# A change to a kernel

A Trainium2 kernel in raw Bass. Each change is traced through the code before it is run; then its result is given, and at the end why.

## The inputs

From the reference program:

~~~python
kernel_name = 'mk_xattn_ffn_d4_seqx_r8_2c4082'
~~~

The reference program's inputs, by name, type and shape:

~~~text
x: float32 [16, 128, 128]
ctx_768: float32 [16, 77, 96]
mask_BxS2_bf1: bool [16, 77]
L0_xattn_Wq: float32 [128, 1024]
L0_xattn_Wkv: float32 [96, 2048]
L0_xattn_Wproj: float32 [1024, 128]
L0_xattn_bproj: float32 [128]
L0_ffn_w_router: float32 [128, 8]
L0_ffn_b_router: float32 [8]
L0_ffn_w1: float32 [8, 128, 512]
L0_ffn_b1: float32 [8, 512]
L0_ffn_w2: float32 [8, 512, 128]
L0_ffn_b2: float32 [8, 128]
L1_xattn_Wq: float32 [128, 1024]
L1_xattn_Wk: float32 [96, 1024]
L1_xattn_Wv: float32 [96, 1024]
L1_xattn_Wo: float32 [1024, 128]
L1_xattn_bo: float32 [128]
L1_ffn_w_gate: int32 [384, 128]
L1_ffn_w_up: int32 [384, 128]
L1_ffn_w_down: int32 [128, 384]
L2_xattn_Wq: float32 [128, 128]
L2_xattn_bq: float32 [128]
L2_xattn_Wkv: float32 [256, 96]
L2_xattn_bkv: float32 [256]
L2_xattn_Wo: float32 [128, 128]
L2_xattn_bo: float32 [128]
L2_ffn_shared_w1: float32 [512, 128]
L2_ffn_shared_w2: float32 [128, 512]
L2_ffn_experts_w1: float32 [8, 512, 128]
L2_ffn_experts_w2: float32 [8, 128, 512]
L2_ffn_gate_w: float32 [8, 128]
L3_xattn_Wq: float32 [128, 128]
L3_xattn_Wk: float32 [96, 128]
L3_xattn_Wv: float32 [96, 128]
L3_xattn_Wo: float32 [128, 128]
L3_ffn_Wg_DN: float32 [128, 8]
L3_ffn_Wl1_ND2H: float32 [8, 128, 512]
L3_ffn_Wl2_NHD: float32 [8, 256, 128]
~~~

## The kernel

This version passes the check below. Parts that the changes do not touch are left out, as marked.

~~~python
import concourse.bass as bass
from concourse import mybir
from contextlib import ExitStack
F32 = mybir.dt.float32
I32 = mybir.dt.int32
U32 = mybir.dt.uint32
U8 = mybir.dt.uint8
ACT = mybir.ActivationFunctionType
ALU = mybir.AluOpType
AX = mybir.AxisListType
ds = bass.ds
P = 128
NB = 16
D = 128
NK = 77
C = 96
H = 16
UH = 4
NU = H // UH
UNITS = NB * NU
UW = UH * NK
KW = H * NK
# ... lines 23 to 33 left out
TILES3 = (NT + (E - 1) * (P - 1)) // P
TILES3 += TILES3 % 2
F0 = 512
F1 = 384
F2 = 512
# ... lines 39 to 59 stand in the diff
def spread(ap, dim, n):
    shape = list(ap.shape)
    assert shape[dim] == 1
    shape[dim] = n
    return ap.broadcast_to(shape)
class Attention:
    def __init__(self, n, wide, scale, bias, mask, wide_n=None, nar_n=None):
# ... lines 67 to 69 left out
        self.x_out = None
# ... lines 71 to 77 left out
class MlpRun:
    def __init__(self, tiles, width, gated, w1, w2, R):
        self.tiles, self.width, self.gated = tiles, width, gated
        self.w1, self.w2, self.R = w1, w2, R
        self.at = self.gates0 = self.rows0 = self.stored0 = 0
# ... lines 83 to 86 left out
class Chain:
    def __init__(self, eng, sem):
        self.eng, self.sem, self.base, self.n = eng, sem, 0, 0
    def link(self, ins):
        ins.then_inc(self.sem, 1)
        self.n += 1
        self.eng.wait_ge(self.sem, self.base + self.n)
    def enter(self, it, steps):
        self.before, self.steps = self.base + self.n, steps
        self.resume(it)
    def resume(self, it):
        self.base, self.n = self.before + it * self.steps, 0
    def leave(self, count):
        assert self.n == self.steps, (self.n, self.steps)
        self.base, self.n = self.before + count * self.steps, 0
class Turns:
    def __init__(self, eng, filled, emptied, banks):
        self.eng, self.filled, self.emptied, self.banks, self.n = eng, filled, emptied, banks, 0
    def bank(self):
        return self.banks[self.n % len(self.banks)]
    def claim(self):
        if self.n >= len(self.banks):
            self.eng.wait_ge(self.emptied, self.n - len(self.banks) + 1)
        return self.bank()
    def fill(self, ins):
        ins.then_inc(self.filled, 1)
        self.n += 1
    def take(self):
        self.eng.wait_ge(self.filled, self.n + 1)
        return self.bank()
# ... lines 117 to 121 left out
def build(nc, A, out, last_layer=8):
    ctx = ExitStack()
    with ctx:
        def sb(name, shape, dt=F32):
            return ctx.enter_context(nc.sbuf_tensor(name, shape, dt))
        def sem(name):
            return ctx.enter_context(nc.semaphore(name))
        psum = ctx.enter_context(nc.psum_tensor("psum", [P, 8 * 512], F32))
        bank = [psum[:, i * 512:(i + 1) * 512] for i in range(8)]
        S_BANK, PT_BANK = bank[0:2], bank[2:4]
        O_BANK, V_BANK, TR_BANK, Y_BANK = bank[4], bank[5], bank[6], bank[7]
        ident = sb("ident", [P, P])
        earlier = sb("earlier", [P, P])
# ... lines 135 to 141 stand in the diff
        steps128 = sb("steps128", [P, E, NB])
        trash = sb("trash", [P, 2, NB])
        X = sb("X", [P, NT])
        XN = sb("XN", [P, NT])
        CT = sb("CT", [C + 1, KW])
        R1 = sb("R1", [P, NB * KW])
        RP = sb("RP", [P, 3840])
        RV = sb("RV", [P, 2 * H * OB])
        RM = sb("RM", [P, H * D])
        RA = sb("RA", [P, 3296])
        RH = sb("RH", [P, 3072])
        RW = sb("RW", [P, 2304])
        wv = sb("wv", [C, H * 64])
# ... lines 155 to 158 left out
        nwo = [sb(f"nwo{i}", [P, D]) for i in range(2)]
# ... lines 160 to 164 left out
        mask8 = sb("mask8", [P, KW], U8)
# ... lines 166 to 187 left out
        rc = {n: sb(f"rc_{n}", [P, NB]) for n in
              "best1 best2 first1 first2 place1 place2 keep1 keep2 gate1 gate2 sum inv diff".split()}
        to_row = [sb(f"to_row{k}", [P, NB], U32) for k in range(2)]
        from_row = [sb(f"from_row{k}", [P, NB], U32) for k in range(2)]
        ec = {n: sb(f"ec_{n}", [P, E]) for n in "count tiles end end2 start".split()}
# ... lines 193 to 197 left out
        T_all = R1
# ... lines 199 to 203 left out
        kbd = [RP[:, i * QW:(i + 1) * QW] for i in range(KBD_RING)]
        vw = [RV[0:NK, i * H * OB:(i + 1) * H * OB].rearrange("k (h e) -> k h e", h=H) for i in range(2)]
        v_keys = [R[0:NK, 0:NB * D].rearrange("k (h b e) -> k h b e", h=H, b=NB) for R in (RH, RV)]
        MT = RM[0:C, :].rearrange("c (h d) -> c h d", h=H)
        kT_all = RM[:, 0:KW]
        ctx_nat = R1[0:NK, 0:NB * C].rearrange("k (b c) -> k b c", b=NB)
        def ra(at, n):
            return RA[:, at:at + n]
        Z = [ra(i * UW, UW) for i in range(2)]
        PR = [ra(2 * UW + i * UW, UW) for i in range(2)]
        PT = [RA[0:NK, 4 * UW + i * 512:4 * UW + (i + 1) * 512].rearrange("k (h q) -> k h q", h=UH) for i in range(2)]
        ON = [ra(4 * UW + 1024 + i * 256, 256) for i in range(2)]
        OT = [ra(4 * UW + 1536 + i * 256, 256).rearrange("p (j q) -> p j q", j=2) for i in range(2)]
        ZN = [ra(i * KW, KW) for i in range(2)]
# ... lines 218 to 225 stand in the diff
        hT0 = [RH[:, i * 1280:(i + 1) * 1280].rearrange("p (f t) -> p f t", f=4) for i in range(2)]
        o0 = [RA[:, i * 384:(i + 1) * 384].rearrange("p (r d) -> p r d", r=3) for i in range(2)]
        b2_rows = RA[:, 768:768 + E * D]
        w1n = RW[:, 0:1152]
        wg1, wu1 = RW[:, 1152:1152 + F1], RW[:, 1152 + F1:1152 + 2 * F1]
        wd1 = RW[:, 1920:2304].rearrange("p (j d) -> p j d", j=3)
        notmask = RW[:, 0:KW]
        hid = [RH[:, i * 512:(i + 1) * 512] for i in range(2)]
        gate = [RH[:, 1024 + i * 384:1024 + (i + 1) * 384] for i in range(2)]
        hidT = [RH[:, 1792 + i * 512:1792 + (i + 1) * 512].rearrange("p (j t) -> p j t", j=4) for i in range(2)]
# ... lines 236 to 238 left out
        shT = [R[:, 0:2048].rearrange("p (f t) -> p f t", f=4) for R in (RP, RH)]
        sh_gate = [RH[:, 2048 + i * 512:2048 + (i + 1) * 512] for i in range(2)]
        w1_2 = R1[:, 0:9 * 512]
        w2_2 = R1[:, 9 * 512:18 * 512]
        nat2 = [R1[:, (18 + i) * 512:(19 + i) * 512] for i in range(4)]
        w1_3 = R1[:, 22 * 512:30 * 512]
        w2_3 = R1[:, 30 * 512:34 * 512]
        rows_d = [nc.dram_tensor(f"rows{i}", [n + (2 * NT if i == 0 else 0), D], F32, kind="Internal")
                  for i, n in enumerate((CAP_ROWS, TILES2 * P, TILES3 * P))]
        outs_d = [nc.dram_tensor(f"outs{i}", [n, D], F32, kind="Internal")
                  for i, n in enumerate((CAP_ROWS, TILES2 * P, TILES3 * P))]
# ... lines 250 to 256 left out
        for n in ("x ctx wqk0 wvo0 wqk1 wvo1 narrow2 narrow3 rowsof misc b2 mlp1 mlp3").split():
# ... lines 258 to 264 left out
        notmask_ready = sem("notmask_ready")
        v_rowed = sem("v_rowed")
        n_kbd, n_vbd = sem("n_kbd"), sem("n_vbd")
        n_xn, n_xT_psum, n_xT = sem("n_xn"), sem("n_xT_psum"), sem("n_xT")
# ... lines 269 to 275 stand in the diff
        o_psum, on_ready = sem("o_psum"), sem("on_ready")
        oT_psum, oT_ready, y_psum = sem("oT_psum"), sem("oT_ready"), sem("y_psum")
        x_done = [sem(f"x_done{i}") for i in range(4)]
        stats_ready = sem("stats_ready")
# ... lines 280 to 291 left out
        sh_psum, sh_gated, sh_ready, so_psum, shared_done = (sem(n) for n in
                                                             "sh_psum sh_gated sh_ready so_psum shared_done".split())
# ... lines 294 to 304 left out
        for L in ATT:
# ... lines 306 to 315 left out
        for R in RT:
# ... lines 317 to 331 left out
        RO3.at = TILES2
# ... lines 333 to 355 left out
        def _(sp):
# ... lines 357 to 429 left out
            if last_layer >= 5:
                sp.wait_ge(emptied, STAGE_END["kv2"])
                for h, k0, k1, c, p0 in PIECES:
                    sp.dma_start(v_rows[p0:p0 + k1 - k0, c, :, :], v_keys[0][k0:k1, h, :, :]).then_inc(v_rowed, 16)
# ... lines 434 to 448 left out
            def load_rows(r):
                R = r.R
                sp.wait_ge(scattered, R.scatter0 + 16 * NB * R.k)
                def one(it, s):
                    if r.at or not isinstance(it, int):
                        sp.wait_ge(mT_psum, r.at + 4 * it + s - 3)
# ... lines 455 to 473 left out
        def _(pool):
            g = nc.gpsimd
            c = Chain(pool, const_step)
            c.link(g.memset(ident[:, :], 0.0))
            g.affine_select(out=ident[:, :], in_=ident[:, :], compare_op=ALU.not_equal, fill=1.0,
                            base=0, pattern=[[-1, P]], channel_multiplier=1).then_inc(ident_ready, 1)
# ... lines 480 to 482 left out
            c.link(g.affine_select(out=earlier[:, :], in_=earlier[:, :], compare_op=ALU.is_ge, fill=1.0,
                                   base=0, pattern=[[-1, P]], channel_multiplier=1))
            c.link(g.memset(headmask[:, :], 1.0))
            c.link(g.affine_select(out=headmask[:, :], in_=headmask[:, :], compare_op=ALU.is_ge, fill=0.0,
                                   base=0, pattern=[[-8, H]], channel_multiplier=1))
            c.link(g.affine_select(out=headmask[:, :], in_=headmask[:, :], compare_op=ALU.is_ge, fill=0.0,
                                   base=7, pattern=[[8, H]], channel_multiplier=-1))
            c.link(g.tensor_copy(slotmask[:, :], headmask[:, 0:4]))
# ... lines 491 to 505 stand in the diff
            c.link(g.iota(tcmp[:, :].bitcast(I32).rearrange("p (t e) -> p t e", e=E), pattern=[[1, TILES2], [0, E]], base=0, channel_multiplier=0))
            c.link(g.tensor_copy(tileno[:, :, :], tcmp[:, :].bitcast(I32).rearrange("p (t e) -> p t e", e=E)))
            c.link(g.iota(ecmp[:, :].bitcast(I32).rearrange("p (e j) -> p e j", e=E), pattern=[[0, E], [P, NB]], base=0, channel_multiplier=0))
            c.link(g.tensor_copy(steps128[:, :, :], ecmp[:, :].bitcast(I32).rearrange("p (e j) -> p e j", e=E)))
            picks = scratch_i[:, 0:2 * NB].rearrange("p (k t) -> p k t", k=2)
            c.link(g.iota(picks, pattern=[[NT, 2], [P, NB]], base=CAP_ROWS, channel_multiplier=1))
# ... lines 512 to 514 left out
            for i, n in enumerate((CAP_ROWS, TILES2 * P, TILES3 * P)):
                view = rows_d[i][0:n, :].rearrange("(t p) d -> p t d", p=P)
                z = spread(zero_tile[:, :].rearrange("p (o d) -> p o d", o=1), 1, n // P)
                pool.dma_start(view, z).then_inc(zeroed, 16)
            def pool_attention(L, R=None):
                def one(it, s, first):
                    b = 2 * it + s
                    if not first:
                        pool.wait_ge(v_psum, L.v0 + 2 * (b - 2) + 2)
                    g.tensor_copy(cts[s][:, :], CT[0:C, ds(b * NK, NK)]).then_inc(cts_ready, 1)
                def pair(it):
                    for s in range(2):
                        one(it, s, False)
                        add_bias(L, 2 * it + s - 2, xn_ready, L.batch0)
                        if R is not None and it + 2 < NB // 2:
                            gather(R, it + 2, s)
                pool.wait_ge(emptied, STAGE_END["ct"])
                if R is not None:
                    gather(R, 0)
                    gather(R, 1)
                one(0, 0, True)
                one(0, 1, True)
                if R is not None:
                    gather(R, 2)
# ... lines 539 to 545 left out
            def add_bias(L, b, normed, base):
                pool.wait_ge(normed, base + b + 1)
                g.tensor_tensor(X[:, ds(b * D, D)], X[:, ds(b * D, D)], bo_rows[L.bias][:, :], ALU.add).then_inc(bias_added, 1)
            def pool_narrow(L, R=None):
                B = L.n0
                def keys(b):
                    if b >= KBD_RING:
                        pool.wait_ge(n_s, 2 * (B + b - KBD_RING + 1))
                    g.tensor_tensor(kbd[b % KBD_RING].rearrange("p (h k) -> p h k", k=NK),
                                    spread(kT_all[:, b * NK:(b + 1) * NK].rearrange("p (o k) -> p o k", o=1), 1, 4),
                                    spread(slotmask[:, :].rearrange("p (h o) -> p h o", o=1), 2, NK),
                                    ALU.mult).then_inc(n_kbd, 1)
                def values(b):
# ... lines 559 to 565 stand in the diff
                pool.wait_ge(so_psum, 4 * (L.nar_n + 1))
                if R is not None:
                    gather(R, 0)
                for b in range(4):
                    keys(b)
                if R is not None:
                    gather(R, 1)
                if L.nar_n == 0:
                    pool.wait_ge(s_psum, 2 * UNITS)
                    for ring in vbd:
# ... lines 576 to 588 stand in the diff
                for t in range(NB):
                    for k in range(R.k):
                        g.indirect_dma_start(R.rows[:, :], bass.IndirectOffsetOnAxis(ap=to_row[k][:, t:t + 1], axis=0),
                                             XN[:, t * D:(t + 1) * D], None).then_inc(scattered, 16)
                pool.wait_ge(scattered, R.scatter0 + 16 * NB * R.k)
            def gather(R, pair, tile=None):
                if pair == 0:
                    for s in range(2):
                        pool.wait_ge(stored[s], STORED_END[R.n])
                first, last = (2 * pair, 2 * pair + 2) if tile is None else (2 * pair + tile, 2 * pair + tile + 1)
                for n in range(R.k * first, R.k * last):
                    t, k, s = n // R.k, n % R.k, n % 4
                    if n >= 4:
                        pool.wait_ge(combined, COMBINE0[R.n] + n - 3)
                    g.indirect_dma_start(got[s][:, :], None, R.outs[0:R.total, :],
                                         bass.IndirectOffsetOnAxis(ap=from_row[k][:, t:t + 1], axis=0)).then_inc(gathered[s], 16)
            def store_rows(r):
                def one(it, s):
                    pool.wait_ge(m2_done, r.at + 2 * it + s + 1)
# ... lines 608 to 640 left out
        def _(pe):
            st = Turns(pe, filled, emptied, bank[0:4])
            mm, tp = nc.tensor.matmul, nc.tensor.transpose
            def prepare_m(n):
# ... lines 645 to 658 left out
                for q in range(4):
                    b = st.claim()
                    for i in range(4):
                        h = 8 * (q // 2) + 2 * i + q % 2
                        at = 64 * (h % 2)
# ... lines 664 to 674 left out
            def pe_attention(L):
                def turn_x(b, s):
# ... lines 677 to 679 left out
                    tp(TR_BANK[:, 0:P], xn[s][:, :], ident[:, :]).then_inc(xnT_psum, 1)
# ... lines 681 to 688 left out
                def scores(U, b, s, u):
                    if u == 0:
                        pe.wait_ge(xnT_ready, L.batch0 + b + 1)
                    if not isinstance(U, int) or U >= 2:
                        pe.wait_ge(z_ready, L.unit0 + U - 1)
                    mm(S_BANK[u % 2][:, 0:UW], xnT[s][:, :], T_all[:, ds(b * KW + u * UW, UW)],
                       start=True, stop=True).then_inc(s_psum, 1)
# ... lines 696 to 702 left out
                def weigh(U, b, s, u):
                    pe.wait_ge(pT_ready, L.unit0 + U + 1)
                    if u == 0:
                        pe.wait_ge(v_ready, L.v0 + 2 * b + 2)
                    if not isinstance(U, int) or U >= 1:
                        pe.wait_ge(on_ready, L.on0 + U)
                    for i in range(UH):
                        h = u * UH + i
                        last = mm(O_BANK[:, i * OB:(i + 1) * OB], PT[u % 2][:, i, :], vw[s][:, h, :], start=True, stop=True)
                    last.then_inc(o_psum, 1)
                def project(U, b, s, u):
                    pe.wait_ge(oT_ready, L.oT0 + U + 1)
                    if u == 0 and (not isinstance(b, int) or b > 0):
                        pe.wait_ge(L.x_out, b)
                    for j in range(2):
                        last = mm(Y_BANK[:, 0:D], OT[u % 2][:, j, :], wo[:, 2 * u + j, :],
                                  start=(u == 0 and j == 0), stop=(u == NU - 1 and j == 1))
                    if u == NU - 1:
                        last.then_inc(y_psum, 1)
                def steps(it):
                    for k in range(2 * NU):
                        U = 2 * NU * it + k
# ... lines 725 to 737 left out
                        if a := stage(3):
# ... lines 739 to 746 left out
                            for j in range(2):
                                last = tp(TR_BANK[:, j * P:(j + 1) * P], ON[u % 2][:, j * P:(j + 1) * P], ident[:, :])
                            last.then_inc(oT_psum, 1)
                        if a := stage(4):
                            project(*a)
# ... lines 752 to 769 left out
                    steps(it)
                steps(NB // 2 - 1)
                steps(NB // 2)
            def pe_narrow(L):
# ... lines 774 to 804 stand in the diff
                    if m >= 2:
                        pe.wait_ge(n_pT, m - 1)
                    for i, ch in enumerate(range(*GROUPS[g])):
                        at = CHUNK_AT[ch]
                        last = tp(bank[4 + m % 2][:, i * P:(i + 1) * P], ZN[b % 2][:, at:at + P], ident[:, :])
                    last.then_inc(n_pT_psum, 1)
                def weigh(b, g):
                    pe.wait_ge(n_pT, 3 * (B + b) + g + 1)
                    if g == 0:
                        pe.wait_ge(n_vbd, B + b + 1)
# ... lines 815 to 863 stand in the diff
                for q in range(4):
                    b = st.claim()
                    for i in range(4):
                        t = 4 * q + i
                        pe.wait_ge(xn_kept, NB * n + t + 1)
                        last = tp(b[:, i * P:(i + 1) * P], XN[:, t * D:(t + 1) * D], ident[:, :])
                    st.fill(last)
            def pe_route(R, n):
                turn_all(n)
                for t in range(NB):
                    if t % 4 == 0:
                        pe.wait_ge(emptied, STAGE_END[f"xn{n}"] - 3 + t // 4)
                    last = mm(TR_BANK[:, t * E:(t + 1) * E], xnT_all[:, t * P:(t + 1) * P], wr[R.n][:, :], start=True, stop=True)
                last.then_inc(logits_psum, 1)
            def pe_shared(S):
                def first(g):
                    for f in range(S.nf):
                        p = S.nf * g + f
                        rhs = xnT_all[:, g * 512:(g + 1) * 512]
                        if S.gate:
                            if p >= 2:
                                pe.wait_ge(sh_ready, S.parts0 + p - 1)
                            mm(bank[2 * (p % 2)][:, :], S.gate(f), rhs, start=True, stop=True).then_inc(sh_psum, 1)
                            mm(bank[2 * (p % 2) + 1][:, :], S.w1(f), rhs, start=True, stop=True).then_inc(sh_psum, 1)
                        else:
                            if p >= 4:
                                pe.wait_ge(sh_ready, S.parts0 + p - 3)
                            mm(bank[p % 4][:, :], S.w1(f), rhs, start=True, stop=True).then_inc(sh_psum, 1)
# ... lines 892 to 906 left out
            def pe_rank(R):
# ... lines 908 to 910 left out
                mm(bank[5][:, 0:NB * E], ones[:, :], both, start=True, stop=True).then_inc(ranked, 1)
            def pe_mlp(r):
# ... lines 913 to 916 left out
                def turn(it, s):
# ... lines 918 to 921 left out
                    if r.at or not isinstance(it, int) or i > 0:
                        pe.wait_ge(mT_ready, r.at + i)
                    tp(tr[:, 0:P], row_in[s][:, :], ident[:, :]).then_inc(mT_psum, 1)
                def expert(it, s):
                    return pe.value_load(texp_i[0:1, ds(4 * it + s, 1)], min_val=0, max_val=E - 1)
                def first(it, s, e):
                    i = 4 * it + s
                    pe.wait_ge(mT_ready, r.at + i + 1)
                    if not isinstance(it, int) or i >= 2:
                        pe.wait_ge(h_ready, r.at + i - 1)
                    mm(h_bank[s % 2][0][:, :], mxT[s % 2][:, :], r.w1[:, ds(e * 512, 512)], start=True, stop=True).then_inc(m1_psum, 1)
                def turn_h(it, s):
                    i = 4 * it + s
                    pe.wait_ge(h_ready, r.at + i + 1)
                    if not isinstance(it, int) or i >= 2:
                        pe.wait_ge(hT_ready, r.at + i - 1)
# ... lines 938 to 940 left out
                def second(it, s, e):
                    i = 4 * it + s
                    pe.wait_ge(hT_ready, r.at + i + 1)
                    if not isinstance(it, int) or i > 0:
                        pe.wait_ge(m2_done, r.at + i)
# ... lines 946 to 1101 left out
            if last_layer >= 7:
                pe.wait_ge(m2_done, RO2.at + RO2.tiles)
# ... lines 1104 to 1112 left out
        def _(act):
            st = Turns(act, filled, emptied, bank[0:4])
            a = nc.scalar.activation
            def copy(o, i):
                return a(o, i, ACT.Copy)
# ... lines 1118 to 1134 left out
            def act_attention(L):
                def turned_x(b, s):
                    act.wait_ge(xnT_psum, L.batch0 + b + 1)
                    copy(xnT[s][:, :], TR_BANK[:, 0:P]).then_inc(xnT_ready, 1)
                def values(b, s, half):
                    act.wait_ge(v_psum, L.v0 + 2 * b + half + 1)
                    copy(vw[s][:, half * 8:half * 8 + 8, 0:64], V_BANK[0:NK, :].rearrange("k (h e) -> k h e", h=8)).then_inc(v_ready, 1)
                def steps(it):
                    for k in range(2 * NU):
                        U = 2 * NU * it + k
# ... lines 1145 to 1150 left out
                        if t := stage(1):
                            V, b, u = t
                            act.wait_ge(pT_psum, L.unit0 + V + 1)
                            copy(PT[u % 2], PT_BANK[u % 2][0:NK, :].rearrange("k (h q) -> k h q", h=UH)).then_inc(pT_ready, 1)
                        if t := stage(3):
                            V, b, u = t
                            act.wait_ge(oT_psum, L.oT0 + V + 1)
                            copy(OT[u % 2], TR_BANK[:, 0:256].rearrange("p (j q) -> p j q", j=2)).then_inc(oT_ready, 1)
# ... lines 1159 to 1167 left out
                        if u == 1:
                            turned_x(b1, s1)
# ... lines 1170 to 1172 left out
                turned_x(0, 0)
# ... lines 1174 to 1180 left out
            def act_narrow(L):
                B = L.n0
                def turned_x(b):
                    act.wait_ge(n_xT_psum, B + b + 1)
                    copy(xnT[b % 2][:, :], TR_BANK[:, 0:P]).then_inc(n_xT, 1)
                def query(b):
                    act.wait_ge(n_q_psum, B + b + 1)
                    if L.n == 2:
                        a(qT[b % 2][:, :], TR_BANK[:, 0:P], ACT.Identity, bias=bq2[:, 0:1]).then_inc(n_q, 1)
                    else:
                        copy(qT[b % 2][:, :], TR_BANK[:, 0:P]).then_inc(n_q, 1)
                def exps(b, half):
                    act.wait_ge(n_z, 2 * (B + b) + half + 1)
                    z = ZN[b % 2][:, half * 2 * QW:(half + 1) * 2 * QW]
                    a(z, z, ACT.Exp, scale=L.scale).then_inc(n_p, 1)
                def turned_p(b, g):
                    m = 3 * (B + b) + g
# ... lines 1198 to 1203 stand in the diff
                act.preload_act_table(ACT.Exp)
                for b in range(2):
                    turned_x(b)
                    query(b)
# ... lines 1208 to 1225 stand in the diff
                    st.empty(copy(xnT_all[:, q * 512:(q + 1) * 512], b[:, :]))
            def act_route(R):
                turned_all()
                act.wait_ge(exps_in, R.n + 1)
# ... lines 1230 to 1233 left out
            def act_shared(S):
                act.preload_act_table(ACT.Silu)
                for p in range(4 * S.nf):
                    g, f = p // S.nf, p % S.nf
                    if S.gate:
                        act.wait_ge(sh_psum, S.products0 + 2 * p + 1)
                        a(sh_gate[p % 2], bank[2 * (p % 2)][:, :], ACT.Silu).then_inc(sh_gated, 1)
                    else:
# ... lines 1242 to 1244 left out
                        a(shT[g % 2][:, f, :], bank[p % 4][:, :], ACT.Silu).then_inc(sh_ready, 1)
            def act_mlp(r):
                w, nj = r.width, r.width // P
                h_bank = [[bank[0], bank[1]], [bank[2], bank[3]]]
                def turned(it, s):
                    i = 2 * it + s
                    act.wait_ge(mT_psum, r.at + i + 1)
                    if not isinstance(it, int) or it > 0:
                        act.wait_ge(m1_psum, r.at + i - 1)
                    copy(mxT[s][:, :], TR_BANK[:, 0:P]).then_inc(mT_ready, 1)
                def bend(it, s):
                    i = 2 * it + s
                    act.wait_ge(m1_psum, r.at + i + 1)
                    if r.gated:
                        if not isinstance(it, int) or it > 0:
                            act.wait_ge(h_ready, r.at + i - 1)
                        a(gate[s][:, 0:w], h_bank[s][0][:, w:2 * w], ACT.Silu).then_inc(g_ready, 1)
                    else:
                        if not isinstance(it, int) or it > 0:
                            act.wait_ge(hT_psum, r.at + i - 1)
# ... lines 1265 to 1277 left out
            def narrow_kv(L):
                if L.n0:
                    act.wait_ge(n_kbd, L.n0)
# ... lines 1281 to 1300 left out
            if last_layer >= 2:
# ... lines 1302 to 1317 left out
                def bend0(it, s):
                    e = 2 * it + s
                    for f in range(4):
# ... lines 1321 to 1323 left out
                        a(hT0[s][:, f, :], bank[f][:, 0:CAP], ACT.Gelu, bias=b1c[:, ds(4 * e + f, 1)]).then_inc(h0_ready, 1)
# ... lines 1325 to 1345 left out
            if last_layer >= 7:
                narrow_kv(ATT[3])
                act.wait_ge(emptied, STAGE_END["kv3"])
                for h, k0, k1, c, p0 in PIECES:
                    act.dma_start(v_rows[p0:p0 + k1 - k0, c, :, :], v_keys[1][k0:k1, h, :, :]).then_inc(v_rowed, 16)
# ... lines 1351 to 1368 left out
        def _(dve):
            v = nc.vector
            c = Chain(dve, dve_step)
            tt, ts, stt = v.tensor_tensor, v.tensor_scalar, v.scalar_tensor_tensor
# ... lines 1373 to 1375 left out
            def norm_stats(it, ready):
                ready(2 * it + 1)
                for s in range(2):
                    xb = X[:, ds((2 * it + s) * D, D)]
# ... lines 1380 to 1400 left out
            def norm_apply(it, free, to):
                free()
                for s in range(2):
                    xb = X[:, ds((2 * it + s) * D, D)]
# ... lines 1405 to 1414 left out
            def norm_group(b0, nb, normed, parts=(0, 1)):
                if 0 in parts:
# ... lines 1417 to 1432 left out
                    c.link(ts(ve, g_mv[:, 0:nb, 1], EPS, None, ALU.add))
                    c.link(ts(r.bitcast(I32), ve.bitcast(I32), -0.5, RSQRT_MAGIC, ALU.mult, ALU.add))
                if 1 in parts:
                    ve, r, t = g_ve[:, 0:nb], g_r[:, 0:nb], g_t[:, 0:nb]
                    for _ in range(3):
                        c.link(stt(t, r, -0.5, r, ALU.mult, ALU.mult))
                        c.link(tt(t, t, ve, ALU.mult))
                        c.link(stt(r, t, 1.5, r, ALU.add, ALU.mult))
                    for i in range(nb):
                        at = (b0 + i) * D
                        ts(XN[:, at:at + D], X[:, at:at + D], g_mv[:, i, 0:1], g_r[:, i:i + 1],
                           ALU.subtract, ALU.mult).then_inc(normed, 1)
            NORM_GROUPS = ((0, 2), (2, 2), (4, 4), (8, 4), (12, 4))
            def dve_narrow(L):
                n, B = L.nar_n, L.n0
                R = RT[1] if L.mask else None
                def combine(b):
                    for k in range(2):
                        j = 2 * (b % 2) + k
                        dve.wait_ge(gathered[j], 16 * (COMBINE0[R.n] // 4 + b // 2 + 1))
                        xb = X[:, b * D:(b + 1) * D]
                        stt(xb, got[j][:, :], rc[f"gate{k + 1}"][:, b:b + 1], xb, ALU.mult, ALU.add).then_inc(combined, 1)
                        dve.wait_ge(combined, COMBINE0[R.n] + 2 * b + k + 1)
                    v.tensor_copy(carry[:, :], ln_mv[:, 0, 0:1])
                def softmax(b, half):
                    dve.wait_ge(n_s, 2 * (B + b) + half + 1)
                    src = psum[:, half * 1024:(half + 1) * 1024].rearrange("p (u x) -> p u x", u=2)[:, :, 0:QW]\
# ... lines 1460 to 1483 stand in the diff
                todo = {}
                if R is not None:
                    for b0, nb in NORM_GROUPS[2:]:
                        for i in range(nb):
                            todo.setdefault(b0 - 6 + i // 2, []).append((combine, (b0 + i,)))
                        todo.setdefault(b0 - 4, []).append((norm_group, (b0, nb, n_xn, (0,))))
                        todo.setdefault(b0 - 3, []).append((norm_group, (b0, nb, n_xn, (1,))))
                    for b0, nb in NORM_GROUPS[:2]:
                        for i in range(nb):
                            combine(b0 + i)
                        norm_group(b0, nb, n_xn)
# ... lines 1495 to 1507 stand in the diff
                sl = L.unit0
                def norm(it, part=None):
                    def ready(n):
                        if L.n > 0:
# ... lines 1512 to 1526 left out
                def add_y(b):
                    dve.wait_ge(y_psum, L.batch0 + b + 1)
                    if L.bias is not None:
                        dve.wait_ge(bias_added, L.b0 + b + 1)
                    xb = X[:, ds(b * D, D)]
                    tt(xb, xb, Y_BANK[:, 0:D], ALU.add).then_inc(L.x_out, 1)
                    dve.wait_ge(L.x_out, b + 1)
                    v.tensor_copy(carry[:, :], ln_mv[:, 0, 0:1])
                    v.bn_stats(all_stats[:, ds(b, 1), :].rearrange("p o s -> p (o s)"), xb).then_inc(stats_ready, 1)
                def steps(it):
                    for k in range(2 * NU):
                        U = 2 * NU * it + k
# ... lines 1539 to 1543 left out
                        if not isinstance(U, int) or U < UNITS:
# ... lines 1545 to 1548 left out
                            tt(Z[u % 2].rearrange("p (h k) -> p h k", h=UH), src,
                               spread(mx[u % 2][:, :].rearrange("p (h o) -> p h o", o=1), 2, NK), ALU.subtract).then_inc(z_ready, 1)
# ... lines 1551 to 1597 left out
            def route(R, at):
# ... lines 1599 to 1615 left out
                if n != 1:
                    c.link(v.tensor_reduce(rc["best1"][:, :], score[:, :, :], AX.X, ALU.max))
                    tt(work[:, :, :], score[:, :, :], rows(rc["best1"]), ALU.subtract).then_inc(exps_in, 1)
# ... lines 1619 to 1631 left out
                if R.k == 2:
                    c.link(stt(cum[:, :, :], pick1[:, :, :], BELOW_ALL, score[:, :, :], ALU.mult, ALU.add))
                    pick(cum, rc["best2"], rc["first2"], pick2)
                    tt(both[:, :, :], pick1[:, :, :], pick2[:, :, :], ALU.add).then_inc(picked, 1)
                else:
                    v.tensor_copy(both[:, :, :], pick1[:, :, :]).then_inc(picked, 1)
                if n == 1:
                    tt(rc["diff"][:, :], rc["best2"][:, :], rc["best1"][:, :], ALU.subtract).then_inc(exps_in, 1)
# ... lines 1640 to 1653 left out
                if n > 0:
# ... lines 1655 to 1662 left out
                    end = s_
# ... lines 1664 to 1697 left out
            def combine_pair(R, it, js=range(4)):
                for j in js:
                    b, k = 2 * it + j // 2, j % 2
                    dve.wait_ge(gathered[j], 16 * (COMBINE0[R.n] // 4 + it + 1))
                    xb = X[:, ds(b * D, D)]
                    stt(xb, got[j][:, :], rc[f"gate{k + 1}"][:, ds(b, 1)], xb, ALU.mult, ALU.add).then_inc(combined, 1)
                    dve.wait_ge(combined, COMBINE0[R.n] + 4 * it + j + 1)
            def combine_last():
                for t in range(NB):
                    s = t % 4
                    dve.wait_ge(gathered[s], 16 * ((COMBINE0[2] + t) // 4 + 1))
                    xb = X[:, t * D:(t + 1) * D]
                    tt(xb, got[s][:, :], xb, ALU.add).then_inc(combined, 1)
            def dve_shared(S, then=None):
                def multiply(g):
                    for f in range(S.nf):
# ... lines 1714 to 1718 left out
                        tt(shT[g % 2][:, f, :], bank[2 * (p % 2) + 1][:, :], sh_gate[p % 2], ALU.mult).then_inc(sh_ready, 1)
                def add(g):
                    dve.wait_ge(so_psum, S.groups0 + g + 1)
                    for t in range(4):
                        xb = X[:, (4 * g + t) * D:(4 * g + t + 1) * D]
                        tt(xb, xb, bank[6 + g % 2][:, t * D:(t + 1) * D], ALU.add).then_inc(shared_done, 1)
# ... lines 1725 to 1734 left out
            def dve_mlp(r):
# ... lines 1736 to 1738 left out
                def multiply(it, s):
                    i = 2 * it + s
                    dve.wait_ge(g_ready, r.gates0 + i + 1)
                    if not isinstance(it, int) or it > 0:
                        dve.wait_ge(hT_psum, r.at + i - 1)
                    tt(hid[s][:, 0:w], h_bank[s][0][:, 0:w], gate[s][:, 0:w], ALU.mult).then_inc(h_ready, 1)
                def turned(it, s):
                    i = 2 * it + s
                    dve.wait_ge(hT_psum, r.at + i + 1)
                    if not isinstance(it, int) or it > 0:
                        dve.wait_ge(m2_psum, r.at + i - 1)
                    v.tensor_copy(hidT[s][:, 0:nj, :], t_bank[s][:, 0:w].rearrange("p (j t) -> p j t", j=nj)).then_inc(hT_ready, 1)
                def finish(it, s):
                    i = 2 * it + s
                    dve.wait_ge(m2_psum, r.at + i + 1)
# ... lines 1754 to 1775 left out
            if last_layer >= 2:
                route(RT[0], 0)
                def finish0(it, s):
# ... lines 1779 to 1785 left out
                    tt(o0[s][0:n, 2, :], bank[4 + s][0:n, 256:384], b2_rows[0:n, ds(e * D, D)], ALU.add).then_inc(o0_ready, 1)
# ... lines 1787 to 1800 left out
            if last_layer >= 5:
                ts(notmask, mask8[:, :], -1.0, MASKED, ALU.add, ALU.mult).then_inc(notmask_ready, 1)
# ... lines 1803 to 1838 left out
~~~

## The check

Each version is built for the chip and then run in the instruction-level simulator with its race detector on. The run must end, and the outputs must be finite and agree with the reference within bounds. A version can fail by a data race, a semaphore race, a deadlock, NaN or inf, wrong values, a read of memory that it has not written, or a refusal by the build. The simulator fills memory that was never written with NaN and refuses most reads of bytes that still belong to an earlier tile.

## Change 1, to the kernel above

~~~diff
--- before.py
+++ after.py
@@ -39,21 +39,25 @@
 F3 = 256
 T_CHUNKS = ((0, 6), (6, 11), (11, 16))
 OB = 65
-CHUNKS = -(-KW // P)
-CHUNK_AT = [min(c * P, KW - P) for c in range(CHUNKS)]
-FIRST_HEAD = [c * P // NK for c in range(CHUNKS)]
+HALF = KW // 2
+HEADS = H // 2
+PER_HALF = -(-HALF // P)
+CHUNKS = 2 * PER_HALF
+CHUNK_AT = [c // PER_HALF * HALF + min(c % PER_HALF * P, HALF - P) for c in range(CHUNKS)]
 VB = 9
-VH = 3
+VW = HEADS * VB
 GROUPS = ((0, 4), (4, 8), (8, CHUNKS))
 QW = 4 * NK
-KBD_RING, VBD_RING = 8, 4
+KBD_RING, VBD_RING = 8, 3
 def head_pieces():
     pieces = []
     for h in range(H):
-        r = h * NK
-        while r < (h + 1) * NK:
-            end = min((h + 1) * NK, (r // P + 1) * P)
-            pieces.append((h, r - h * NK, end - h * NK, r // P, r - CHUNK_AT[r // P]))
+        half, r = h // HEADS, h % HEADS * NK
+        first = r
+        while r < first + NK:
+            end = min(first + NK, (r // P + 1) * P)
+            c = half * PER_HALF + r // P
+            pieces.append((h, r - first, end - first, c, half * HALF + r - CHUNK_AT[c]))
             r = end
     return pieces
 PIECES = head_pieces()
@@ -135,7 +139,7 @@
         ones = sb("ones", [P, P])
         headmask = sb("headmask", [P, H])
         slotmask = sb("slotmask", [P, 4])
-        rowmask = sb("rowmask", [P, CHUNKS, VH])
+        rowmask = sb("rowmask", [P, CHUNKS, HEADS])
         v_rows = sb("v_rows", [P, CHUNKS, NB, 8])
         desc8 = sb("desc8", [P, NB, E])
         tileno = sb("tileno", [P, TILES2, E])
@@ -218,8 +222,9 @@
         PTn = [RH[:, i * 512:(i + 1) * 512] for i in range(3)]
         ONn = [RH[:, 1536 + i * P:1536 + (i + 1) * P] for i in range(2)]
         OTn = [RH[:, 1792 + i * P:1792 + (i + 1) * P] for i in range(2)]
-        vbd = [R1[:, 34 * 512 + i * CHUNKS * VH * VB:34 * 512 + (i + 1) * CHUNKS * VH * VB]
-               .rearrange("p (c j x) -> p c j x", c=CHUNKS, j=VH) for i in range(VBD_RING)]
+        OSn = [RH[0:VW, 2048 + i * 256:2048 + (i + 1) * 256] for i in range(2)]
+        vbd = [R1[:, 34 * 512 + i * CHUNKS * VW:34 * 512 + (i + 1) * CHUNKS * VW]
+               .rearrange("p (c j x) -> p c j x", c=CHUNKS, j=HEADS) for i in range(VBD_RING)]
         rows0 = RA[:, 0:CAP_ROWS].rearrange("p (t d) -> p t d", d=D)
         w1s = [RW[:, i * 512:(i + 1) * 512] for i in range(2)]
         w2s = [RW[:, 1024 + i * 512:1024 + (i + 1) * 512].rearrange("p (f d) -> p f d", f=4) for i in range(2)]
@@ -269,7 +274,7 @@
         n_q_psum, n_q = sem("n_q_psum"), sem("n_q")
         n_s, n_z, n_p = sem("n_s"), sem("n_z"), sem("n_p")
         n_pT_psum, n_pT = sem("n_pT_psum"), sem("n_pT")
-        n_o, n_on, n_oT_psum, n_oT, n_y = (sem(n) for n in "n_o n_on n_oT_psum n_oT n_y".split())
+        n_o, n_os, n_ob, n_on, n_oT_psum, n_oT, n_y = (sem(n) for n in "n_o n_os n_ob n_on n_oT_psum n_oT n_y".split())
         v_psum, v_ready = sem("v_psum"), sem("v_ready")
         s_psum, z_ready, p_ready = sem("s_psum"), sem("z_ready"), sem("p_ready")
         pT_psum, pT_ready = sem("pT_psum"), sem("pT_ready")
@@ -491,15 +496,16 @@
             for i in range(1, 4):
                 c.link(g.tensor_tensor(slotmask[:, :], slotmask[:, :], headmask[:, 4 * i:4 * i + 4], ALU.add))
             c.link(g.memset(rowmask[:, :, :], 1.0))
-            for i, h in enumerate(FIRST_HEAD):
+            for i in range(CHUNKS):
+                at = CHUNK_AT[i] - i // PER_HALF * HALF
                 c.link(g.affine_select(out=rowmask[:, i, :], in_=rowmask[:, i, :], compare_op=ALU.is_ge, fill=0.0,
-                                       base=CHUNK_AT[i] - h * NK, pattern=[[-NK, VH]], channel_multiplier=1))
+                                       base=at, pattern=[[-NK, HEADS]], channel_multiplier=1))
                 c.link(g.affine_select(out=rowmask[:, i, :], in_=rowmask[:, i, :], compare_op=ALU.is_ge, fill=0.0,
-                                       base=h * NK + NK - 1 - CHUNK_AT[i], pattern=[[NK, VH]], channel_multiplier=-1))
-            last = CHUNKS - 1
-            c.link(g.affine_select(out=rowmask[:, last, :], in_=rowmask[:, last, :], compare_op=ALU.is_ge, fill=0.0,
-                                   base=CHUNK_AT[last] - last * P, pattern=[[0, VH]], channel_multiplier=1))
-            c.link(g.memset(v_rows[:, last, :, :], 0.0))
+                                       base=NK - 1 - at, pattern=[[NK, HEADS]], channel_multiplier=-1))
+            for i in (PER_HALF - 1, CHUNKS - 1):
+                c.link(g.affine_select(out=rowmask[:, i, :], in_=rowmask[:, i, :], compare_op=ALU.is_ge, fill=0.0,
+                                       base=HALF - PER_HALF * P, pattern=[[0, HEADS]], channel_multiplier=1))
+                c.link(g.memset(v_rows[:, i, :, :], 0.0))
             scratch_i = texp_i
             c.link(g.iota(tcmp[:, 0:NB * E].bitcast(I32).rearrange("p (t e) -> p t e", e=E), pattern=[[0, NB], [-1, E]], base=8, channel_multiplier=0))
             c.link(g.tensor_copy(desc8[:, :, :], tcmp[:, 0:NB * E].bitcast(I32).rearrange("p (t e) -> p t e", e=E)))
@@ -559,7 +565,7 @@
                     if b >= VBD_RING:
                         pool.wait_ge(n_o, B + b - VBD_RING + 1)
                     g.tensor_tensor(vbd[b % VBD_RING][:, :, :, 0:8],
-                                    spread(v_rows[:, :, b, :].rearrange("p c (o e) -> p c o e", o=1), 2, VH),
+                                    spread(v_rows[:, :, b, :].rearrange("p c (o e) -> p c o e", o=1), 2, HEADS),
                                     spread(rowmask[:, :, :].rearrange("p c (j o) -> p c j o", o=1), 3, 8),
                                     ALU.mult).then_inc(n_vbd, 1)
                 pool.wait_ge(emptied, STAGE_END[f"kv{L.n}"])
@@ -576,13 +582,13 @@
                         g.tensor_copy(ring[:, :, :, 8:9], rowmask[:, :, :].rearrange("p c (j o) -> p c j o", o=1))
                 pool.wait_ge(v_rowed, 16 * len(PIECES) * (L.nar_n + 1))
                 for b in range(NB):
+                    if R is not None and b + 4 < NB:
+                        gather(R, (b + 4) // 2, b % 2)
                     values(b)
                     if b + 4 < NB:
                         keys(b + 4)
                     if L.bias is not None:
                         add_bias(L, b, n_xn, B)
-                    if R is not None and b + 4 < NB:
-                        gather(R, (b + 4) // 2, b % 2)
             def scatter(R):
                 pool.wait_ge(zeroed, 16 * 3)
                 pool.wait_ge(routed, R.n + 1)
@@ -774,31 +780,30 @@
                 n, B = L.nar_n, L.n0
                 def turn_x(b):
                     pe.wait_ge(n_xn, B + b + 1)
-                    if b == 1:
-                        pe.wait_ge(n_q, B + 1)
-                    elif b > 2:
-                        pe.wait_ge(n_oT, B + b - 2)
+                    if 0 < b < 4:
+                        pe.wait_ge(n_q, B + b)
+                    elif b >= 4:
+                        pe.wait_ge(L.x_out, b - 3)
                     tp(TR_BANK[:, 0:P], XN[:, b * D:(b + 1) * D], ident[:, :]).then_inc(n_xT_psum, 1)
                 def query(b):
                     pe.wait_ge(n_xT, B + b + 1)
                     mm(TR_BANK[:, 0:P], nwq[n][:, :], xnT[b % 2][:, :], start=True, stop=True).then_inc(n_q_psum, 1)
-                def scores(b, half):
-                    if half == 0:
-                        pe.wait_ge(n_q, B + b + 1)
-                        pe.wait_ge(n_kbd, B + b + 1)
+                def scores(b):
+                    pe.wait_ge(n_q, B + b + 1)
+                    pe.wait_ge(n_kbd, B + b + 1)
                     if b > 0:
-                        pe.wait_ge(n_z, 2 * (B + b - 1) + half + 1)
-                    quads = (2 * half, 2 * half + 1)
+                        pe.wait_ge(n_z, 2 * (B + b))
                     if L.mask:
-                        for u in quads:
+                        for u in range(4):
                             at = 32 * u
                             out_of = spread(notmask[at:at + 1, b * NK:(b + 1) * NK].rearrange("p (o k) -> p o k", o=1), 1, 4)
                             mm(bank[u][:, 0:QW], ones[at:at + 1, :], out_of, start=True, stop=False, tile_position=(at, 0))
-                    for u in quads:
+                    for u in range(4):
                         at = 32 * u
                         last = mm(bank[u][:, 0:QW], qT[b % 2][at:at + 32, :], kbd[b % KBD_RING][at:at + 32, :],
                                   start=not L.mask, stop=True, tile_position=(at, 0))
-                    last.then_inc(n_s, 1)
+                        if u % 2 == 1:
+                            last.then_inc(n_s, 1)
                 def turn_p(b, g):
                     m = 3 * (B + b) + g
                     pe.wait_ge(n_p, 2 * (B + b) + (1 if g == 0 else 2))
@@ -815,49 +820,56 @@
                         if b > 0:
                             pe.wait_ge(n_on, B + b)
                     for i, ch in enumerate(range(*GROUPS[g])):
-                        nh = min(VH, H - FIRST_HEAD[ch])
-                        last = mm(bank[7][:, FIRST_HEAD[ch] * VB:(FIRST_HEAD[ch] + nh) * VB], PTn[g][:, i * P:(i + 1) * P],
-                                  vbd[b % VBD_RING][:, ch, 0:nh, :].rearrange("p j x -> p (j x)"),
-                                  start=(ch == 0), stop=(ch == CHUNKS - 1), skip_group_check=True)
+                        half = ch // PER_HALF
+                        last = mm(bank[7][0:VW, half * P:(half + 1) * P],
+                                  vbd[b % VBD_RING][:, ch, :, :].rearrange("p j x -> p (j x)"), PTn[g][:, i * P:(i + 1) * P],
+                                  start=(ch % PER_HALF == 0), stop=(ch % PER_HALF == PER_HALF - 1))
                     if g == 2:
                         last.then_inc(n_o, 1)
+                def turn_back(b):
+                    pe.wait_ge(n_os, B + b + 1)
+                    for half in range(2):
+                        last = tp(bank[7][:, 256 + half * VW:256 + (half + 1) * VW], OSn[b % 2][:, half * P:(half + 1) * P],
+                                  ident[0:VW, 0:VW])
+                    last.then_inc(n_ob, 1)
                 def turn_o(b):
                     pe.wait_ge(n_on, B + b + 1)
-                    pe.wait_ge(n_q, B + min(b + 3, NB))
+                    if b + 3 < NB:
+                        pe.wait_ge(n_q, B + b + 4)
+                    else:
+                        pe.wait_ge(L.x_out, b)
                     tp(TR_BANK[:, 0:P], ONn[b % 2], ident[:, :]).then_inc(n_oT_psum, 1)
                 def project(b):
                     pe.wait_ge(n_oT, B + b + 1)
-                    pe.wait_ge(n_z, 2 * (B + min(b + 2, NB)))
-                    if b == NB - 1:
-                        pe.wait_ge(L.x_out, NB - 1)
-                    mm(bank[3][:, 384:512], OTn[b % 2], nwo[n][:, :], start=True, stop=True).then_inc(n_y, 1)
+                    mm(TR_BANK[:, P:2 * P], OTn[b % 2], nwo[n][:, :], start=True, stop=True).then_inc(n_y, 1)
                 if L.mask:
                     pe.wait_ge(notmask_ready, 1)
                 for b in range(2):
                     turn_x(b)
                     query(b)
-                scores(0, 0)
-                scores(0, 1)
+                scores(0)
                 for t in range(NB + 1):
                     if t < NB:
                         turn_p(t, 0)
-                        if t + 1 < NB:
-                            scores(t + 1, 0)
                     if t > 0:
-                        turn_o(t - 1)
-                        project(t - 1)
-                    if t + 1 < NB:
-                        scores(t + 1, 1)
+                        turn_back(t - 1)
                     if t + 2 < NB:
                         turn_x(t + 2)
+                    if t + 1 < NB:
+                        scores(t + 1)
+                    if t + 2 < NB:
+                        query(t + 2)
                     if t < NB:
                         turn_p(t, 1)
                         turn_p(t, 2)
+                    if t > 0:
+                        turn_o(t - 1)
+                    if t < NB:
                         weigh(t, 0)
-                    if t + 2 < NB:
-                        query(t + 2)
+                        weigh(t, 1)
+                    if t > 0:
+                        project(t - 1)
                     if t < NB:
-                        weigh(t, 1)
                         weigh(t, 2)
                 pe.wait_ge(L.x_out, NB)
             def turn_all(n):
@@ -1198,6 +1210,9 @@
                     act.wait_ge(n_pT_psum, m + 1)
                     w = (GROUPS[g][1] - GROUPS[g][0]) * P
                     copy(PTn[g][:, 0:w], bank[4 + m % 2][:, 0:w]).then_inc(n_pT, 1)
+                def sums(b):
+                    act.wait_ge(n_o, B + b + 1)
+                    copy(OSn[b % 2], bank[7][0:VW, 0:2 * P]).then_inc(n_os, 1)
                 def turned_o(b):
                     act.wait_ge(n_oT_psum, B + b + 1)
                     copy(OTn[b % 2], TR_BANK[:, 0:P]).then_inc(n_oT, 1)
@@ -1208,18 +1223,21 @@
                 for t in range(NB + 1):
                     if t < NB:
                         exps(t, 0)
+                    if t > 0:
+                        sums(t - 1)
+                    if t < NB:
                         turned_p(t, 0)
-                    if t > 0:
-                        turned_o(t - 1)
+                    if t + 2 < NB:
+                        turned_x(t + 2)
                     if t < NB:
                         exps(t, 1)
                     if t + 2 < NB:
-                        turned_x(t + 2)
+                        query(t + 2)
                     if t < NB:
                         turned_p(t, 1)
                         turned_p(t, 2)
-                    if t + 2 < NB:
-                        query(t + 2)
+                    if t > 0:
+                        turned_o(t - 1)
             def turned_all():
                 for q in range(4):
                     b = st.take()
@@ -1460,24 +1478,20 @@
                         .rearrange("p u (h k) -> p u h k", k=NK)
                     m = mx16[b % 2][:, 8 * half:8 * half + 8].rearrange("p (u h) -> p u h", u=2)
                     c.link(v.tensor_reduce(m, src, AX.X, ALU.max))
-                    if half == 1 and b >= 2:
-                        add_y(b - 2)
                     dst = ZN[b % 2][:, half * 2 * QW:(half + 1) * 2 * QW].rearrange("p (u h k) -> p u h k", u=2, k=NK)
                     tt(dst, src, spread(m.rearrange("p u (h o) -> p u h o", o=1), 3, NK), ALU.subtract).then_inc(n_z, 1)
                 def normalise(b):
-                    dve.wait_ge(n_o, B + b + 1)
-                    o = bank[7][:, 0:H * VB].rearrange("p (h x) -> p h x", x=VB)
+                    dve.wait_ge(n_ob, B + b + 1)
+                    o = bank[7][:, 256:256 + H * VB].rearrange("p (h x) -> p h x", x=VB)
                     c.link(v.reciprocal(rs16[:, :], o[:, :, 8]))
                     tt(ONn[b % 2].rearrange("p (h e) -> p h e", e=8), o[:, :, 0:8],
                        spread(rs16[:, :].rearrange("p (h o) -> p h o", o=1), 2, 8), ALU.mult).then_inc(n_on, 1)
                 def add_y(b):
                     dve.wait_ge(n_y, B + b + 1)
-                    if b + 2 < NB:
-                        dve.wait_ge(n_s, 2 * (B + b + 3))
                     if L.bias is not None:
                         dve.wait_ge(bias_added, L.b0 + b + 1)
                     xb = X[:, b * D:(b + 1) * D]
-                    tt(xb, xb, bank[3][:, 384:512], ALU.add).then_inc(L.x_out, 1)
+                    tt(xb, xb, TR_BANK[:, P:2 * P], ALU.add).then_inc(L.x_out, 1)
                     dve.wait_ge(L.x_out, b + 1)
                     v.tensor_copy(carry[:, :], ln_mv[:, 0, 0:1])
                     v.bn_stats(all_stats[:, b, :], xb).then_inc(stats_ready, 1)
@@ -1495,13 +1509,14 @@
                 for t in range(-2, NB + 1):
                     if 0 <= t < NB:
                         softmax(t, 0)
+                    if t >= 2:
+                        add_y(t - 2)
+                    if 0 <= t < NB:
+                        softmax(t, 1)
                     if t > 0:
                         normalise(t - 1)
-                    if 0 <= t < NB:
-                        softmax(t, 1)
                     for part, about in todo.get(t, ()):
                         part(*about)
-                add_y(NB - 2)
                 add_y(NB - 1)
             NORM_PARTS = {1: (0, 1), 2: (2,), 3: (3, 4)}
             def dve_attention(L):
~~~

### Trace

1. The hunks, in order.
   - Constants: HALF = 616, HEADS = 8, PER_HALF = 5, CHUNKS = 10, CHUNK_AT = 0, 128, 256, 384, 488, 616, 744, 872, 1000, 1104, VW = 72, VBD_RING = 3. PIECES is cut per half.
   - `rowmask` becomes [P,10,8]. `OSn` is RH[0:72, 2048:2560]. `vbd` slots hold 720 columns from R1 column 17408. Semaphores `n_os` and `n_ob` are new.
   - Pool: new mask construction, two memsets of `v_rows`, spread by HEADS, and `gather` moved ahead of `values(b)`.
   - PE: new waits on TR_BANK, undivided `scores`, weigh with operands swapped into bank 7 columns 0:256, `turn_back` into 256:400, `project` into TR_BANK[:,128:256], new order.
   - ACT: `sums`, new order. DVE: `normalise` from 256:400, `add_y` from TR_BANK, new order.

2. Are extents sound? 17408 + 3*720 = 19568, below R1's 19712; four slots would reach 20288, hence ring 3. nat2 and the stage 3 weights end at 34*512 = 17408. OSn ends at 2560 of 3072. PTn, ONn and OTn end at 2048. sh_gate shares 2048:3072, but DVE's multiply reads it before the `so_psum` and `n_xn` chain that narrow attention follows. Later `hidT` and `sh_gate` writes wait on PE results issued after `turn_back`. `rowmask` grows by 200 bytes. Lines 199-203 and 236-238, which may name other views, are left out.

3. Do masks and pieces agree? Head 0 of half 1: r = 0, c = 5, p0 = 616 - 616 = 0. Row 512 of half 0: c = 4, p0 = 512 - 488 = 24; half 1: 616 + 512 - 1104 = 24. The mask base is 616 - 640 = -24, so p >= 24 is kept. Partitions 0..23 of chunks 4 and 9 are zeroed, and every other partition is covered by pieces. Head test: p + at - 77j in 0..76, with `at` local to the half. Pieces are 8 + 4 per half, 24 in all, and the wait uses `len(PIECES)`. No NaN arises from an unwritten `v_rows` partition.

4. Are weigh's shapes right? lhsT is vbd [128 keys, 72], rhs is PTn [128 keys, 128 queries], output [72,128], giving rows 9j + x. Column 8 of each head holds rowmask, thus the sum. Start occurs at ch 0 and ch 5, stop at ch 4 and ch 9. The Trainium skill's PSUM page says a first matmul clears bits of the whole bank on its quadrants: does ch 5 damage half 0? Half 0 is finished at ch 4, and only bits are cleared, not data. The halves never interleave, so dropping `skip_group_check` is harmless.

5. `turn_back`: input OSn [72,128], identity [72,72], output [128,72] twice at 256 and 328. `normalise` views 144 columns as (16 h, 9). Head order is 0..7 then 8..15. Legal and consistent; all operands start at partition 0, and the output ends at column 400.

6. Bank 7 conflicts? `sums(b)` waits `n_o`; `turn_back(b)` waits `n_os` B+b+1; `normalise(b)` waits `n_ob` B+b+1; `weigh(b+1,0)` waits `n_on` B+b+1. A strict cycle PE, ACT, PE, DVE, PE results.

7. Bank 6 is now shared by ACT readers and DVE's `add_y`. Iteration t: turn_x(t+2), ACT copy, query (waits n_xT), ACT copy, turn_o(t-1) (waits n_q B+t+3, that is query(t+2)), ACT copy, project (waits n_oT), then DVE add_y(t-1).
   - t = 0: turn_x(2) waits n_q B+2. t = 1: turn_x(3) waits n_q B+3, with no project earlier.
   - t = 2: turn_x(4) waits x_out 1, so add_y(0) has read. Middle t = 8: turn_x(10) waits x_out 7, covering project(6) of t = 7.
   - t = 14: no turn_x, so turn_o(13) waits x_out 13, covering project(12). t = 15 waits 14, t = 16 waits 15. The final `L.x_out, NB` covers the last.
   The removed n_z wait in project and n_s wait in add_y guarded bank 3 columns 384:512, which narrow attention no longer uses for y.

8. Banks 0..3: scores(b) waits n_z 2(B+b), both halves of b-1 read. n_s is incremented at u = 1 and u = 3, and the TensorE page says matmuls complete in program order even across tiles, so half 0's increment covers u = 0 and 1. DVE then reads banks 0,1 while PE writes 2,3.

9. SBUF rings. vbd: values(3) waits n_o B+1, weigh(0) complete. OSn: sums(2) follows n_o of b = 2, issued after turn_back(0). ONn: normalise(2) follows turn_back(2) at t = 3, after turn_o(0) at t = 1. OTn: turn_o(2) follows project(0). PTn[0]: turn_p(t,0) follows weigh(t-1,2). ZN: scores(2) at t = 1 follows turn_p(0,*). Group 0 reads columns 0:512, inside the first exp half 0:616.

10. Deadlock between PE, ACT and DVE? At t = 2 DVE does softmax(2,0) (scores from t = 1), then add_y(0), which needs project(0) at PE t = 1. That needs turn_o(0), hence normalise(0) at DVE t = 1, done. PE t = 2: turn_p(2,0), then turn_back(1) needs ACT sums(1), placed after exps(2,0) and before turned_p(2,0); matched. turn_x(4) needs add_y(0). scores(3) needs softmax(2,1), which follows add_y(0). query(4), then turn_p 1 and 2 match ACT's order, turned_o(1) last. At t = 16: turn_back(15) with sums(15), add_y(14), normalise(15), turn_o(15), project(15), then add_y(15). It drains.

11. Does the moved gather close a cycle? Gathering tile b+4 waits for combine(b+2). Combines 0..3 precede the loop, 4,5 at t = -2, 6,7 at -1, 8,9 at 2, 10,11 at 3, 12,13 at 6, 14,15 at 7.
   - combine(8) needs pool b = 4, after values(3) with n_o of 0. combine(9) needs b = 5, after values(4) with n_o of 1, which needs softmax(1) and normalise(0).
   - combine(10) at t = 3 needs b = 6: values(5) waits n_o of 2, needing normalise(1) and add_y(0) at t = 2; the gather waits combine(8) of t = 2. combine(11) needs values(6), n_o of 3: normalise(2), add_y(1) and softmax(3) at t = 3 precede that todo.
   - combine(15) at t = 7 needs b = 11: values(10) waits n_o of 7, needing normalise(6) and add_y(5), both earlier in t = 7; the gather waits combine(13) of t = 6.
   - turn_x(8) and turn_x(12) need norms at t = 5 and 9, both reachable.
   The tightest places are satisfied.

12. Across layers, column 8 of vbd is written only for nar_n 0 after `s_psum` 2*UNITS, when T_all is finished with. Printed later R1 users stop at 17408, so it survives. values(0..2) of the second layer follow the `so_psum` wait, after the earlier weighs.

13. Weighed: no printed line shows a fault. The riskiest new access is DVE's add_y read of TR_BANK beside PE and ACT traffic; `pe.wait_ge(L.x_out, b - 3)`, and at the tail `pe.wait_ge(L.x_out, b)`, close it. Remaining doubt lies in omitted views of RH and R1. The forecast is a pass.

Verdict before the run: it passes the check (chance of passing: 85 in 100).

### Result

The version passed the check. It also gave the right result on a Trainium2 chip.

## Why change 1 passed

A near version deadlocked:

~~~text
DeadlockException: Deadlock detected!
simulate(): machine quiescent with 20 timeline(s) still parked — deadlock:
  core 0 I-11084: parked on SemWait { wait: SyncWait { sync_type: semaphore, id: 179, ant_name: Some("gathered2"), wait_mode: sem_ge_imm, wait_value: Some(192), wait_reg: None }, receive_overhead_ns: 7 }
  core 0 I-1144: parked on SemWait { wait: SyncWait { sync_type: semaphore, id: 142, ant_name: Some("n_o"), wait_mode: sem_ge_imm, wait_value: Some(17), wait_reg: None }, receive_overhead_ns: 35 }
[cut]
~~~

From that version to this one:

~~~diff
--- before.py
+++ after.py
@@ -583,4 +583,6 @@
                 pool.wait_ge(v_rowed, 16 * len(PIECES) * (L.nar_n + 1))
                 for b in range(NB):
+                    if R is not None and b + 4 < NB:
+                        gather(R, (b + 4) // 2, b % 2)
                     values(b)
                     if b + 4 < NB:
@@ -588,6 +590,4 @@
                     if L.bias is not None:
                         add_bias(L, b, n_xn, B)
-                    if R is not None and b + 4 < NB:
-                        gather(R, (b + 4) // 2, b % 2)
             def scatter(R):
                 pool.wait_ge(zeroed, 16 * 3)
~~~

The riskiest place is the Pool loop of the masked narrow layer, because the ring shrank to `KBD_RING, VBD_RING = 8, 3`. `values(3)` now waits `pool.wait_ge(n_o, B + b - VBD_RING + 1)`, the end of batch 0's weigh. That weigh needs DVE's softmax of batch 0 at t = 0. But DVE runs `combine(6)` and `combine(7)` at t = -1, and tile 7's gather is issued at Pool's b = 3.

The new order puts `gather(R, (b + 4) // 2, b % 2)` before `values(b)`. Tile 7's two gathers wait only for combines 11 and 12 of this layer, batch 5's at t = -2. The cycle is open.

The near version had the gather after `values(b)`. One parked wait is n_o 17, which is Pool's `values(3)` with B = 16. ACT's `sums(0)` waits for the same value, but it stands behind `exps(0, 0)`, which needs DVE's t = 0. The other is gathered2 192 = 16 * 12, which fits batch 7, k = 0 if `COMBINE0[R.n]` is 32. That constant's definition is not printed. By the printed order the pair is this: DVE waits for tile 7, and Pool waits for batch 0's weigh. The rule comes from the code: queues issue in order, and a wait blocks what stands behind it. The message fits it, and moving only these two lines ended the deadlock.

In the kernel before the change `VBD_RING` was 4, so `values(3)` did not wait, and the late gather was harmless.

The trace in hindsight. The forecast was right, but its check of the deciding place has a hole. Step 11 asked whether the moved gather closes a cycle and checked combines 8 to 11 and 15, then closed with "The tightest places are satisfied". The near version stopped at combine(7) at t = -1, whose tile 7 comes at Pool b = 3, beside the first `n_o` wait; it was never tested. It also never said why the gather was moved. Step 13 ranked TR_BANK as riskiest, while the near run stopped in the gather order. The recounted sizes, pieces and bank 6 waits stand. Steps 2 and 13 left doubt on omitted views of RH and R1; the run shows no fault there in the simulator, and the chip gave the right result.

To carry over. When a buffer ring is made shorter, find the first iteration that now waits and list what stands behind that wait on the same in-order queue. Check whether the other engine needs any of it before it can produce the awaited increment, including work done in the negative or prologue trips.
